# Table building over four PSUM banks with a paired split, earlier reload of the final phase's rows, and early Sqrt table loads

A Trainium2 kernel in raw Bass, reviewed for correctness before it was run.

## The reference

~~~python
import numpy as np
import jax
import jax.numpy as jnp
def _softmax(x, axis=-1):
    return jax.nn.softmax(x, axis=axis)
def _gelu(x):
    return jax.nn.gelu(x, approximate=True)
def _silu(x):
    return jax.nn.silu(x)
def _sigmoid(x):
    return jax.nn.sigmoid(x)
def _layernorm(x, axis=-1, eps=1e-05):
    m = jnp.mean(x, axis=axis, keepdims=True)
    v = jnp.var(x, axis=axis, keepdims=True)
    return (x - m) / jnp.sqrt(v + eps)
def _scatter_add(tgt, idx, src, axis=0):
    return tgt.at[idx].add(src)
def _segment_sum(src, seg, n):
    return jax.ops.segment_sum(src, seg, n)
kernel_name = 'mk_gnn_resnorm_d2_gnn_r32_351ebc'
def setup_inputs(seed: int=0):
    np.random.seed(seed)
    _w = jnp.asarray
    def _rec_inputs():
        import jax
        import jax.numpy as jnp
        _gk = jax.random.key(seed)
        x = -0.000202 + 1 * jax.random.normal(jax.random.fold_in(_gk, 1), (3125, 128), jnp.float32)
        src = jax.random.randint(jax.random.fold_in(_gk, 2), (100000,), 0, 3125, jnp.int32)
        dst = jax.random.randint(jax.random.fold_in(_gk, 3), (100000,), 0, 3125, jnp.int32)
        _o = jnp.argsort(dst, stable=True)
        src = src[_o]
        dst = dst[_o]
        return (x, src, dst)
    x, src, dst = _rec_inputs()
    def _L0_gnn_setup():
        import jax, jax.numpy as jnp
        import numpy as np
        D = 128
        STEPS = 2
        N = 50000
        E = 15625
        def _mlp2(h, W1, b1, W2, b2):
            return jax.nn.relu(h @ W1 + b1) @ W2 + b2
        key = jax.random.key(seed)
        ks = jax.random.split(key, 16)
        s = 1.0 / np.sqrt(2 * D)
        t = 1.0 / np.sqrt(D)
        inp = {'x': jax.random.normal(ks[0], (N, D), dtype=jnp.float32), 'edge_index': jax.random.randint(ks[1], (2, E), 0, N, dtype=jnp.int64), 'msg_W1': jax.random.uniform(ks[2], (2 * D, D), jnp.float32, -s, s), 'msg_b1': jnp.zeros((D,), jnp.float32), 'msg_W2': jax.random.uniform(ks[3], (D, D), jnp.float32, -t, t), 'msg_b2': jnp.zeros((D,), jnp.float32), 'upd_W1': jax.random.uniform(ks[4], (2 * D, D), jnp.float32, -s, s), 'upd_b1': jnp.zeros((D,), jnp.float32), 'upd_W2': jax.random.uniform(ks[5], (D, D), jnp.float32, -t, t), 'upd_b2': jnp.zeros((D,), jnp.float32), 'att_W1': jax.random.uniform(ks[6], (2 * D, D), jnp.float32, -s, s), 'att_b1': jnp.zeros((D,), jnp.float32), 'att_W2': jax.random.uniform(ks[7], (D, 1), jnp.float32, -t, t), 'att_b2': jnp.zeros((1,), jnp.float32), 'glb_W': jax.random.uniform(ks[8], (D, D), jnp.float32, -t, t), 'glb_b': jnp.zeros((D,), jnp.float32)}
        return inp
    _L0_gnn_all = _L0_gnn_setup()
    _L0_gnn_in = {k: v for k, v in _L0_gnn_all.items() if k in ('msg_W1', 'msg_b1', 'msg_W2', 'msg_b2', 'upd_W1', 'upd_b1', 'upd_W2', 'upd_b2', 'att_W1', 'att_b1', 'att_W2', 'att_b2', 'glb_W', 'glb_b')}
    del _L0_gnn_all
    def _L1_gnn_setup():
        import jax, jax.numpy as jnp
        import numpy as np
        N_NODES = 50000
        N_EDGES = 25000
        D_IN = 128
        D_OUT = 128
        key = jax.random.key(seed)
        ks = jax.random.split(key, 12)
        sc_in = 1.0 / np.sqrt(D_IN)
        sc_out = 1.0 / np.sqrt(D_OUT)
        return {'feature': jax.random.normal(ks[0], (N_NODES, D_IN), dtype=jnp.float32), 'Wq': jax.random.uniform(ks[1], (D_IN, D_OUT), jnp.float32, -sc_in, sc_in), 'bq': jax.random.uniform(ks[2], (D_OUT,), jnp.float32, -sc_in, sc_in), 'Wk': jax.random.uniform(ks[3], (D_IN, D_OUT), jnp.float32, -sc_in, sc_in), 'bk': jax.random.uniform(ks[4], (D_OUT,), jnp.float32, -sc_in, sc_in), 'Wv': jax.random.uniform(ks[5], (D_IN, D_OUT), jnp.float32, -sc_in, sc_in), 'bv': jax.random.uniform(ks[6], (D_OUT,), jnp.float32, -sc_in, sc_in), 'Wl': jax.random.uniform(ks[7], (D_OUT, D_OUT), jnp.float32, -sc_out, sc_out), 'bl': jax.random.uniform(ks[8], (D_OUT,), jnp.float32, -sc_out, sc_out), 'src': jax.random.randint(ks[9], (N_EDGES,), 0, N_NODES, dtype=jnp.int32), 'dst': jax.random.randint(ks[10], (N_EDGES,), 0, N_NODES, dtype=jnp.int32)}
    _L1_gnn_all = _L1_gnn_setup()
    _L1_gnn_in = {k: v for k, v in _L1_gnn_all.items() if k in ('Wq', 'bq', 'Wk', 'bk', 'Wv', 'bv', 'Wl', 'bl')}
    del _L1_gnn_all
    return {'x': x, 'src': src, 'dst': dst, 'L0_gnn_msg_W1': _L0_gnn_in['msg_W1'], 'L0_gnn_msg_b1': _L0_gnn_in['msg_b1'], 'L0_gnn_msg_W2': _L0_gnn_in['msg_W2'], 'L0_gnn_msg_b2': _L0_gnn_in['msg_b2'], 'L0_gnn_upd_W1': _L0_gnn_in['upd_W1'], 'L0_gnn_upd_b1': _L0_gnn_in['upd_b1'], 'L0_gnn_upd_W2': _L0_gnn_in['upd_W2'], 'L0_gnn_upd_b2': _L0_gnn_in['upd_b2'], 'L0_gnn_att_W1': _L0_gnn_in['att_W1'], 'L0_gnn_att_b1': _L0_gnn_in['att_b1'], 'L0_gnn_att_W2': _L0_gnn_in['att_W2'], 'L0_gnn_att_b2': _L0_gnn_in['att_b2'], 'L0_gnn_glb_W': _L0_gnn_in['glb_W'], 'L0_gnn_glb_b': _L0_gnn_in['glb_b'], 'L1_gnn_Wq': _L1_gnn_in['Wq'], 'L1_gnn_bq': _L1_gnn_in['bq'], 'L1_gnn_Wk': _L1_gnn_in['Wk'], 'L1_gnn_bk': _L1_gnn_in['bk'], 'L1_gnn_Wv': _L1_gnn_in['Wv'], 'L1_gnn_bv': _L1_gnn_in['bv'], 'L1_gnn_Wl': _L1_gnn_in['Wl'], 'L1_gnn_bl': _L1_gnn_in['bl']}
def reference(x, src, dst, L0_gnn_msg_W1, L0_gnn_msg_b1, L0_gnn_msg_W2, L0_gnn_msg_b2, L0_gnn_upd_W1, L0_gnn_upd_b1, L0_gnn_upd_W2, L0_gnn_upd_b2, L0_gnn_att_W1, L0_gnn_att_b1, L0_gnn_att_W2, L0_gnn_att_b2, L0_gnn_glb_W, L0_gnn_glb_b, L1_gnn_Wq, L1_gnn_bq, L1_gnn_Wk, L1_gnn_bk, L1_gnn_Wv, L1_gnn_bv, L1_gnn_Wl, L1_gnn_bl):
    import jax
    import jax.numpy as jnp
    def _L0_gnn_ref(x, edge_index, msg_W1, msg_b1, msg_W2, msg_b2, upd_W1, upd_b1, upd_W2, upd_b2, att_W1, att_b1, att_W2, att_b2, glb_W, glb_b):
        import jax, jax.numpy as jnp
        import numpy as np
        D = 128
        STEPS = 2
        N = 50000
        E = 15625
        def _mlp2(h, W1, b1, W2, b2):
            return jax.nn.relu(h @ W1 + b1) @ W2 + b2
        num_nodes = x.shape[0]
        src, dst = (edge_index[0], edge_index[1])
        global_repr = jax.nn.relu(jnp.mean(x, axis=0, keepdims=True) @ glb_W + glb_b)
        h = x
        for _ in range(STEPS):
            edge_feat = jnp.concatenate([h[src], h[dst]], axis=-1)
            messages = _mlp2(edge_feat, msg_W1, msg_b1, msg_W2, msg_b2)
            att = jax.nn.sigmoid(_mlp2(edge_feat, att_W1, att_b1, att_W2, att_b2))
            weighted = messages * att
            aggregated = jax.ops.segment_sum(weighted, dst, num_segments=num_nodes)
            combined = jnp.concatenate([h, aggregated], axis=-1)
            new_h = _mlp2(combined, upd_W1, upd_b1, upd_W2, upd_b2)
            h = new_h + h + global_repr
        return h
    def _L1_gnn_ref(feature, Wq, bq, Wk, bk, Wv, bv, Wl, bl, src, dst):
        import jax, jax.numpy as jnp
        import numpy as np
        N_NODES = 50000
        N_EDGES = 25000
        D_IN = 128
        D_OUT = 128
        n = feature.shape[0]
        q = feature @ Wq + bq
        k = feature @ Wk + bk
        v = feature @ Wv + bv
        s = jnp.sum(q[dst] * k[src], axis=-1)
        m = jax.ops.segment_max(s, dst, num_segments=n)
        e = jnp.exp(s - m[dst])
        denom = jax.ops.segment_sum(e, dst, num_segments=n)
        w = e / denom[dst]
        agg = jax.ops.segment_sum(w[:, None] * v[src], dst, num_segments=n)
        deg = jax.ops.segment_sum(jnp.ones_like(s), dst, num_segments=n)
        v_out = jnp.where(deg[:, None] > 0, agg, v)
        return jax.nn.relu(v_out @ Wl + bl)
    edge_index = jnp.stack([src, dst])
    x = _layernorm(x + _L0_gnn_ref(x, edge_index, L0_gnn_msg_W1, L0_gnn_msg_b1, L0_gnn_msg_W2, L0_gnn_msg_b2, L0_gnn_upd_W1, L0_gnn_upd_b1, L0_gnn_upd_W2, L0_gnn_upd_b2, L0_gnn_att_W1, L0_gnn_att_b1, L0_gnn_att_W2, L0_gnn_att_b2, L0_gnn_glb_W, L0_gnn_glb_b), axis=-1)
    x = _layernorm(x + _L1_gnn_ref(x, L1_gnn_Wq, L1_gnn_bq, L1_gnn_Wk, L1_gnn_bk, L1_gnn_Wv, L1_gnn_bv, L1_gnn_Wl, L1_gnn_bl, src, dst), axis=-1)
    return x
_drawn_inputs = setup_inputs
def setup_inputs(seed=0):
    import zlib
    import numpy as np
    out = dict(_drawn_inputs(seed))
    spreads = {'L0_gnn_msg_b1': (0.0, 0.1),
     'L0_gnn_msg_b2': (0.0, 0.1),
     'L0_gnn_upd_b1': (0.0, 0.1),
     'L0_gnn_upd_b2': (0.0, 0.1),
     'L0_gnn_att_b1': (0.0, 0.8),
     'L0_gnn_glb_b': (0.0, 0.1)}
    factors = {'L0_gnn_glb_W': 8.0, 'L1_gnn_bq': 3.07, 'L1_gnn_bk': 8.0}
    for name, (base, spread) in spreads.items():
        noise = np.random.default_rng([zlib.crc32(name.encode()), seed]).standard_normal(out[name].shape)
        drawn = base * np.exp(spread * noise) if base else spread * noise
        out[name] = jnp.asarray(drawn.astype(out[name].dtype))
    for name, factor in factors.items():
        out[name] = (out[name] * factor).astype(out[name].dtype)
    return out
~~~

## The kernel before

This version passed the check below.

Parts that the change does not touch are left out, as marked.

~~~python
import concourse.bass as bass
import concourse.mybir as mybir
import numpy as np
from contextlib import ExitStack
F32, BF16, I32 = mybir.dt.float32, mybir.dt.bfloat16, mybir.dt.int32
ALU, ACT, AX = mybir.AluOpType, mybir.ActivationFunctionType, mybir.AxisListType
P = 128
N, E, D = 3125, 100000, 128
NT = 26
NPAD = NT * P
CH = NPAD // 8
TG = 8
NG = 98
BODIES = NG // 2
WIN = 42
PAIRS = TG // 2
LAYERS = 2
SLOTS = 4
ROUNDS = -(-(N + 1) // WIN)
BIG = 3.0e38
PIECE = CH // 4
EPS = 1e-5
def build(nc, x, idx, dst_pm, dst_gm, w, out):
    A_tab = nc.dram_tensor("A_tab", (NPAD, 2 * D), F32, kind="Internal").ap()
    B_tab = nc.dram_tensor("B_tab", (NPAD, 3 * 2 * D), BF16, kind="Internal").ap()
    X_tab = nc.dram_tensor("X_tab", (NPAD, D), F32, kind="Internal").ap()
    Q_tab = nc.dram_tensor("Q_tab", (NPAD, 3 * (D + 1)), BF16, kind="Internal").ap()
    with ExitStack() as ctx:
        def sb(name, shape, dt=F32):
            return ctx.enter_context(nc.sbuf_tensor(name, shape, dt))
        def pb(name, shape, dt=F32):
            return ctx.enter_context(nc.psum_tensor(name, shape, dt))
        def sem(name):
            return ctx.enter_context(nc.semaphore(name))
        def sems(name, *dims):
            if not dims:
                return sem(name)
            return [sems(f"{name}_{k}", *dims[1:]) for k in range(dims[0])]
        hT = sb("hT", [P, NPAD])
        xT = sb("xT", [P, NPAD])
        xN = sb("xN", [P, NT, D])
        acc = sb("acc", [P, 2, NPAD])
        mrun = sb("mrun", [P, NPAD])
        ident = sb("ident", [P, P])
        iota_w = sb("iota_w", [P, 3, WIN])
        ident16 = sb("ident16", [P, P], BF16)
        iota16 = sb("iota16", [P, 3 * WIN], BF16)
        rel16 = sb("rel16", [P, NG * TG], BF16)
        centre = sb("centre", [P, P])
        eps_c = sb("eps_c", [P, 1])
        dstI = sb("dstI", [P, NG * TG], I32)
        dst0 = sb("dst0", [P, NG * TG])
        dst_rel = sb("dst_rel", [P, NG * TG])
        rowsI = sb("rowsI", [NG, TG * P], I32)
        rmin = sb("rmin", [NG, 1])
        rmax = sb("rmax", [NG, 1])
        span = sb("span", [NG, 1])
        base0 = sb("base0", [1, NG])
        baseF = sb("baseF", [1, NG])
        baseI = sb("baseI", [1, NG], I32)
        spanm = sb("spanm", [1, 1])
        steps = sb("steps", [1, ROUNDS])
        within = sb("within", [1, ROUNDS])
        count = sb("count", [1, 1])
        roundsI = sb("roundsI", [1, 1], I32)
        wcat = sb("wcat", [P, 4 * D])
        b1parts = sb("b1parts", [P, 2 * D], BF16)
        ones16 = sb("ones16", [P, P], BF16)
        attw = sb("attw", [P, D])
        attb = sb("attb", [P, 1])
# ... lines 71 to 151 left out
        staged, tab_ps, a_copied, hi_done, res_done, mid_done, lo_done, a_out, b_out = (sems(n, 2) for n in (
            "staged", "tab_ps", "a_copied", "hi_done", "res_done", "mid_done", "lo_done", "a_out", "b_out"))
        idx_ld, win_ld = sems("idx_ld", 2), sems("win_ld", 2)
        gathered = sems("gathered", 2, PAIRS)
        oh_ready, ohp_ready, oht_ready, mask_ready = sems("oh_ready", 2), sems("ohp_ready", 2), sems("oht_ready", 2, 2), sem("mask_ready")
        picked, dotted = sems("picked", 2, PAIRS), sems("dotted", 2, PAIRS)
        added = sems("added", 2, PAIRS)
        wt_ready, ohw_ready, summed, sum_out, scat_done, merged = (sems(n, 2) for n in (
            "wt_ready", "ohw_ready", "summed", "sum_out", "scat_done", "merged"))
        u_lin, u_pre, u_relu, u_new, u_h = (sems(n, 2) for n in ("u_lin", "u_pre", "u_relu", "u_new", "u_h"))
        n_y, n_rows, n_mu, n_d, n_c, n_var, n_std, n_r, n_x1, n_turned, n_back, x_out = (sems(n, 2) for n in (
            "n_y", "n_rows", "n_mu", "n_d", "n_c", "n_var", "n_std", "n_r", "n_x1", "n_turned", "n_back", "x_out"))
        (s_spread, s_max, s_hi, s_mid, s_lo, s_me, s_mer, s_sub, s_mnew, s_diff, s_ed, s_scaled) = (
            sem(n) for n in ("s_spread", "s_max", "s_hi", "s_mid", "s_lo", "s_me", "s_mer", "s_sub",
                             "s_mnew", "s_diff", "s_ed", "s_scaled"))
        f_kept, f_sel, f_rows, f_winv, f_mul, x1_ld = (sems(n, 2) for n in (
            "f_kept", "f_sel", "f_rows", "f_winv", "f_mul", "x1_ld"))
        out_sem = sems("out_sem", 2)
        block = ctx.enter_context(nc.Block())
        LOADS = 27
        FULL, REST = N // P, N % P
        TB = NT // 2
        CB = NPAD // CH // 2
        GROUPS4 = list(range(0, NT, 4))
        def rounds(eng):
            eng.wait_ge(ready_all, 1)
            eng.nop(nofuse=True)
            return eng.value_load(roundsI[0:1, 0:1], min_val=1, max_val=ROUNDS)
        def window(eng, g):
            return eng.value_load(baseI[0:1, bass.ds(g, 1)], min_val=0, max_val=NPAD - WIN)
        def chunk(t, c):
            return t[:, bass.ds(c * CH, CH)]
        def group_tick(r, g):
            return r * NG + g + 1
        def ticks(p, body, g):
            return p * BODIES + body * (SLOTS // 2) + g // 2 + 1
        def pipeline(eng, p, step, tail):
            def one(body, g, prev=True, nxt=True):
                step(SLOTS * body + g, g % SLOTS, ticks(p, body, g), ticks(p, body, g - 1), ticks(p, body, g + 1), prev, nxt)
            one(0, 0, prev=False)
            with eng.Fori(0, (NG - 2) // SLOTS) as body:
                for g in range(1, SLOTS + 1):
                    one(body, g)
            last = NG - 1
            one(last // SLOTS, last % SLOTS, nxt=False)
            tail(last, last % SLOTS, ticks(p, 0, last))
        @block.sync
        def _(sp):
# ... lines 200 to 226 left out
            R = rounds(sp)
            def one_pass(p, win, tab):
                sp.wait_ge(base_ready, p + 1)
                sp.nop(nofuse=True)
                width = win.shape[2]
                def step(g, u, ticks):
                    if ticks is not None:
                        for q in range(PAIRS):
                            sp.wait_ge(gathered[u][q], ticks * 32)
                            sp.nop(nofuse=True)
                    sp.dma_start(idx_st[:, u, :], idx[bass.ds(g * P, P), :]).then_inc(idx_ld[u], 16)
                    row = window(sp, g)
                    if ticks is not None:
                        sp.wait_ge(picked[u][PAIRS - 1], ticks)
                        sp.nop(nofuse=True)
                    for k in range(3):
                        sp.dma_start(win[k * WIN:(k + 1) * WIN, u, :],
                                     tab[bass.ds(row, WIN), k * width:(k + 1) * width]).then_inc(win_ld[u], 16)
                step(0, 0, None)
                step(1, 1, None)
                with sp.Fori(1, BODIES) as j:
                    step(2 * j, 0, p * BODIES + j)
                    step(2 * j + 1, 1, p * BODIES + j)
            def store_tables(q, rows, parts, parts_n):
                with sp.Fori(0, TB) as b:
                    for u in range(2):
                        n = q * TB + b + 1
                        at = bass.ds((2 * b + u) * P, P)
                        if rows is not None:
                            sp.wait_ge(a_copied[u], n)
                            sp.nop(nofuse=True)
                            sp.dma_start(rows[at, :], tabA[:, u, :]).then_inc(a_out[u], 16)
                        sp.wait_ge(lo_done[u], n)
                        sp.nop(nofuse=True)
                        sp.dma_start(parts[at, :].rearrange("p (k d) -> p k d", k=3),
                                     tabB[:, u, :, 0:parts_n]).then_inc(b_out[u], 16)
                for u in range(2):
                    sp.wait_ge(b_out[u], (q + 1) * (TB * 16) + 16)
                    sp.nop(nofuse=True)
            with sp.Fori(0, LAYERS) as l:
                store_tables(l, A_tab, B_tab, 2 * D)
                with sp.Fori(0, R) as r:
                    one_pass(l * R + r, bwin, B_tab)
            def rows_of(tab, c):
                return tab[bass.ds(c * CH, CH), :].rearrange("(k p) d -> p k d", k=4)
            with sp.Fori(0, CB) as b:
                for u in range(2):
                    sp.wait_ge(n_x1[u], b + 1)
                    sp.nop(nofuse=True)
                    sp.dma_start(rows_of(X_tab, 2 * b + u), outn[:, u, :, :]).then_inc(x_out[u], 16)
            store_tables(LAYERS, None, Q_tab, D + 1)
            with sp.Fori(0, R) as r:
                one_pass(LAYERS * R + r, qwin, Q_tab)
            def load_x1(c, u):
                sp.dma_start(x1n[:, u, :, :], rows_of(X_tab, c)).then_inc(x1_ld[u], 16)
            def store_out(c, u, n, known):
                sp.wait_ge(n_x1[u], n)
                sp.nop(nofuse=True)
                for k in range(4):
                    m = PIECE if known is None else min(PIECE, N - known * CH - k * PIECE)
                    if m > 0:
                        at = c * CH + k * PIECE
                        rows = bass.ds(at, PIECE) if known is None else slice(at, at + m)
                        sp.dma_start(out[rows, :], outn[0:m, u, k, :]).then_inc(out_sem[u], 16)
            for u in range(2):
                sp.wait_ge(x_out[u], CB * 16 + 16)
                sp.nop(nofuse=True)
                load_x1(u, u)
            with sp.Fori(0, CB - 1) as b:
                for u in range(2):
                    store_out(2 * b + u, u, CB + b + 1, None)
                    load_x1(2 * b + u + 2, u)
            for u in range(2):
                store_out(2 * (CB - 1) + u, u, 2 * CB, 2 * (CB - 1) + u)
            for u in range(2):
                pieces = sum(min(4, max(0, -(-(N - c * CH) // PIECE))) for c in range(u, 2 * CB, 2))
                sp.wait_ge(out_sem[u], 64 + 16 * pieces)
                sp.nop(nofuse=True)
        @block.gpsimd
        def _(pool):
            nc.gpsimd.memset(ident[:, :], 0.0).then_inc(ident_done, 1)
            nc.gpsimd.iota(iota_w[:, :, :], pattern=[[0, 3], [1, WIN]], base=0, channel_multiplier=0,
                           allow_small_or_imprecise_dtypes=True).then_inc(ident_done, 1)
            nc.gpsimd.iota(steps[:, :], pattern=[[WIN, ROUNDS]], base=0, channel_multiplier=0,
# ... lines 311 to 315 left out
            R = rounds(pool)
            def wait_for_table(q):
                for u in range(2):
                    pool.wait_ge(a_out[u], (q + 1) * (TB * 16) + 16)
                    pool.nop(nofuse=True)
            def fetch(u, t, row, tab):
                nc.gpsimd.indirect_dma_start(
                    row, None, tab,
                    bass.IndirectOffsetOnAxis(ap=idx_st[:, u, t:t + 1], axis=0)).then_inc(gathered[u][t // 2], 16)
            def gather_a(p):
                with pool.Fori(0, BODIES) as j:
                    n = p * BODIES + j + 1
                    for u in range(2):
                        pool.wait_ge(idx_ld[u], n * 16)
                        pool.nop(nofuse=True)
                        for t in range(TG):
                            if t % 2 == 0:
                                pool.wait_ge(added[u][t // 2], n)
                                pool.nop(nofuse=True)
                            fetch(u, t, arow[:, u, t, :], A_tab)
# ... lines 336 to 366 left out
        @block.scalar
        def _(act):
            for k, first in enumerate(GROUPS4):
                m = min(4, NT - first)
                act.wait_ge(xt_ps, k + 1)
                act.nop(nofuse=True)
                nc.scalar.copy(xT[:, first * P:(first + m) * P], bank[k % 2][:, 0:m * P]).then_inc(xt_done, 1)
            act.wait_ge(setup_pe, 3)
            act.nop(nofuse=True)
            nc.scalar.activation(col(GH), bank[3][:, 0:1], ACT.Relu, bias=col(GLB)).then_inc(setup_act, 1)
            R = rounds(act)
            def tables(q, width, b_at, with_rows):
                def stage_tile(b, u):
                    nc.scalar.copy(stage[:, u, :], hT[:, bass.ds((2 * b + u) * P, P)]).then_inc(staged[u], 1)
                def body(b, nxt):
                    n = q * TB + b + 1
                    for u in range(2):
                        act.wait_ge(tab_ps[u], n)
                        act.nop(nofuse=True)
                        if with_rows:
                            act.wait_ge(a_out[u], n * 16)
                            act.nop(nofuse=True)
                            nc.scalar.copy(tabA[:, u, :], bank[u][:, 0:2 * D]).then_inc(a_copied[u], 1)
                        act.wait_ge(b_out[u], n * 16)
                        act.nop(nofuse=True)
                        nc.scalar.copy(tabB[:, u, 0, 0:width], bank[u][:, b_at:b_at + width]).then_inc(hi_done[u], 1)
                        if nxt:
                            stage_tile(b + 1, u)
                for u in range(2):
                    stage_tile(0, u)
                with act.Fori(0, TB - 1) as b:
                    body(b, True)
                body(TB - 1, False)
            def transposed(u, n, masked):
                act.wait_ge(ohp_ready[u], n)
                act.nop(nofuse=True)
                for h in range(2):
                    part = slice(h * 512, (h + 1) * 512)
                    nc.scalar.copy(oht[:, u, part], ohp[u][0:3 * WIN, part]).then_inc(oht_ready[u][h], 1)
                if masked:
                    nc.scalar.activation(mask[:, u, :], ohp[u][0:WIN, :], ACT.Copy, scale=BIG / 2, bias=-BIG / 2
                                         ).then_inc(mask_ready, 1)
            def sums_out(u, n):
                act.wait_ge(summed[u], n + SLOTS // 2)
                act.nop(nofuse=True)
                nc.scalar.copy(ssum[:, u, :], scat[u][0:WIN, 0:D + 1]).then_inc(sum_out[u], 1)
            def message_pass(p):
                def step(g, s, n, m, k, prev, nxt):
                    u = s % 2
                    for q in range(PAIRS):
                        two = slice(2 * q, 2 * q + 2)
                        act.wait_ge(added[u][q], n + 1)
                        act.nop(nofuse=True)
                        nc.scalar.activation(relu[:, u, two, 0:D], pre[:, u, two, 0:D], ACT.Relu)
                        if q == PAIRS - 1 and prev:
                            sums_out(1 - u, m)
                    if nxt:
                        transposed(1 - u, k, False)
                    act.wait_ge(dotted[u][PAIRS - 1], n)
                    act.nop(nofuse=True)
                    nc.scalar.activation(wt[:, u, :], lg[:, u, :], ACT.Sigmoid, bias=attb[:, :]).then_inc(wt_ready[u], 1)
                transposed(0, ticks(p, 0, 0), False)
                pipeline(act, p, step, lambda g, s, n: sums_out(s % 2, n))
            def update(l):
                with act.Fori(0, CB) as b:
                    n = l * CB + b + 1
                    for u in range(2):
                        act.wait_ge(u_pre[u], n)
                        act.nop(nofuse=True)
                        nc.scalar.activation(hid[:, u, :], t1[:, u, :], ACT.Relu, bias=col(UB1)).then_inc(u_relu[u], 1)
            with act.Fori(0, LAYERS) as l:
                act.wait_ge(u_h[1], l * CB + 1)
                act.nop(nofuse=True)
                tables(l, 2 * D, 2 * D, True)
                with act.Fori(0, R) as r:
                    message_pass(l * R + r)
                update(l)
            def norm(q):
                for u in range(2):
                    act.wait_ge(n_var[u], q)
                    act.nop(nofuse=True)
                    nc.scalar.activation(ystd[:, u, :], yvar[:, u, :], ACT.Sqrt, scale=1.0 / D,
                                         bias=eps_c[0:PIECE, :]).then_inc(n_std[u], 1)
            with act.Fori(0, CB) as b:
                for u in range(2):
                    act.wait_ge(n_rows[u], b + 1)
                    act.nop(nofuse=True)
                    nc.scalar.copy(yc[:, u, :, :], rows_ps[u]).then_inc(n_d[u], 1)
                norm(b + 1)
                for u in range(2):
                    act.wait_ge(n_turned[u], b + 1)
                    act.nop(nofuse=True)
                    nc.scalar.copy(chunk(hT, 2 * b + u), bank[2 + u][:, 0:CH]).then_inc(n_back[u], 1)
            for u in range(2):
                act.wait_ge(n_back[u], CB + 1)
                act.nop(nofuse=True)
            tables(LAYERS, D + 1, 0, False)
            def attention_pass(p, r):
                def step(g, s, n, m, k, prev, nxt):
                    u = s % 2
                    a = group_tick(r, g)
                    if nxt:
                        transposed(1 - u, k, True)
                    if prev:
                        sums_out(1 - u, m)
                    act.wait_ge(s_sub, a)
                    act.nop(nofuse=True)
                    nc.scalar.activation(wt[:, u, :], sm[:, :], ACT.Exp).then_inc(wt_ready[u], 1)
                    act.wait_ge(s_diff, a)
                    act.nop(nofuse=True)
                    nc.scalar.activation(ed[:, u, :, :], diff[:, :, :], ACT.Exp).then_inc(s_ed, 1)
                transposed(0, ticks(p, 0, 0), True)
                pipeline(act, p, step, lambda g, s, n: sums_out(s % 2, n))
            with act.Fori(0, R) as r:
                attention_pass(LAYERS * R + r, r)
            with act.Fori(0, CB) as b:
                norm(CB + b + 1)
        @block.vector
        def _(v):
            v_ = nc.vector
            def three_parts(parts, whole, rest, part, ticks):
                v_.tensor_copy(part[0], whole).then_inc(setup_dve, 1)
                v.wait_ge(setup_dve, ticks + 1)
                v.nop(nofuse=True)
                v_.tensor_scalar(parts[:, :], part[0], ident[:, 0:1], None, ALU.mult)
                v_.tensor_tensor(rest, whole, part[0], ALU.subtract).then_inc(setup_dve, 1)
                v.wait_ge(setup_dve, ticks + 2)
                v.nop(nofuse=True)
                v_.tensor_copy(part[1], rest).then_inc(setup_dve, 1)
                v.wait_ge(setup_dve, ticks + 3)
                v.nop(nofuse=True)
                v_.scalar_tensor_tensor(out=parts[:, :], in0=part[1], scalar=ident[:, 1:2], in1=parts[:, :],
                                        op0=ALU.mult, op1=ALU.add)
                v_.tensor_tensor(part[2], rest, part[1], ALU.subtract).then_inc(setup_dve, 1)
                v.wait_ge(setup_dve, ticks + 4)
                v.nop(nofuse=True)
                v_.scalar_tensor_tensor(out=parts[:, :], in0=part[2], scalar=ident[:, 2:3], in1=parts[:, :],
                                        op0=ALU.mult, op1=ALU.add).then_inc(setup_dve, 1)
            v_.memset(xN[:, FULL:NT, :], 0.0).then_inc(const_done, 1)
            v_.memset(ones16[:, :], 1.0)
            v_.memset(eps_c[:, :], EPS)
            v_.memset(relu[:, :, :, D:D + 1], 1.0).then_inc(const_done, 1)
            for s in (added[0] + added[1], res_done):
                for one in s:
                    v.sem_inc(one, 1)
            for u in range(2):
                v.sem_inc(summed[u], SLOTS // 2)
                v.sem_inc(n_back[u], 1)
            v.wait_ge(loaded, 16 * LOADS)
            v.nop(nofuse=True)
            v_.tensor_reduce(rmin[:, :], rowsI[:, :], AX.X, ALU.min).then_inc(setup_dve, 1)
            v_.tensor_reduce(rmax[:, :], rowsI[:, :], AX.X, ALU.max).then_inc(setup_dve, 1)
            v.wait_ge(setup_dve, 2)
            v.nop(nofuse=True)
            v_.tensor_tensor(span[:, :], rmax[:, :], rmin[:, :], ALU.subtract).then_inc(setup_dve, 1)
            v.wait_ge(setup_pe, 1)
            v.nop(nofuse=True)
            v_.tensor_copy(base0[:, :], bank[2][0:1, 0:NG])
            v_.tensor_reduce(spanm[:, :], bank[2][0:1, NG:2 * NG], AX.X, ALU.max).then_inc(setup_dve, 1)
            v_.tensor_tensor(dst0[:, :].rearrange("p (g t) -> p g t", t=TG),
                             dstI[:, :].rearrange("p (g t) -> p g t", t=TG),
                             bank[2][:, 2 * NG:3 * NG].unsqueeze(2).to_broadcast([P, NG, TG]), ALU.subtract)
            v.wait_ge(setup_dve, 4)
            v.nop(nofuse=True)
# ... lines 531 to 537 left out
            v.nop(nofuse=True)
            v_.reduce_sum(count[:, :], within[:, :], AX.X).then_inc(setup_dve, 1)
            v.wait_ge(setup_dve, 6)
            v.nop(nofuse=True)
            v_.tensor_copy(roundsI[:, :], count[:, :]).then_inc(ready_all, 1)
            v.wait_ge(setup_pe, 2)
            v.nop(nofuse=True)
# ... lines 545 to 550 left out
            for k, first in enumerate(GROUPS4):
                m = min(4, NT - first)
                v.wait_ge(xt_done, k + 1)
                v.nop(nofuse=True)
                v_.tensor_copy(hT[:, first * P:(first + m) * P], xT[:, first * P:(first + m) * P])
            v_.reduce_sum(col(SUMX), xT[:, 0:N], AX.X).then_inc(setup_dve, 1)
            v.wait_ge(setup_dve, 13)
# ... lines 558 to 560 left out
            v.nop(nofuse=True)
            v_.tensor_copy(msg_upd[:, :], bank[3][:, 3 * P:4 * P]).then_inc(u_h[0], 1)
            v_.tensor_tensor(gcol[:, :], col(GH), col(UB2), ALU.add).then_inc(u_h[1], 1)
            v_.tensor_copy(Wqk[:, :], bank[4][:, 2 * P:3 * P + 1])
            v_.tensor_copy(Wvl[:, :], bank[5][:, 0:D])
            v_.tensor_tensor(t1[:, 0, 0:D], bvl[:, :], bank[5][:, 2 * P + 1:3 * P + 1], ALU.add).then_inc(setup_dve, 1)
            v.wait_ge(setup_dve, 15)
            v.nop(nofuse=True)
            v_.tensor_scalar(bvl[:, :], t1[:, 0, 0:D], ident[:, 0:1], None, ALU.mult)
            three_parts(qk_parts, bank[5][:, P:2 * P + 1], t2[:, 0, 0:D + 1], [junk[:, k, :] for k in range(3)], 15)
            R = rounds(v)
            def split(q, width, b_at):
                with v.Fori(0, TB) as b:
                    n = q * TB + b + 1
                    for u in range(2):
                        v.wait_ge(hi_done[u], n)
                        v.nop(nofuse=True)
                        v_.tensor_tensor(res[:, u, 0:width], bank[u][:, b_at:b_at + width], tabB[:, u, 0, 0:width],
                                         ALU.subtract).then_inc(res_done[u], 1)
                        v.wait_ge(res_done[u], n + 1)
                        v.nop(nofuse=True)
                        v_.tensor_copy(tabB[:, u, 1, 0:width], res[:, u, 0:width]).then_inc(mid_done[u], 1)
                        v.wait_ge(mid_done[u], n)
                        v.nop(nofuse=True)
                        v_.tensor_tensor(tabB[:, u, 2, 0:width], res[:, u, 0:width], tabB[:, u, 1, 0:width],
                                         ALU.subtract).then_inc(lo_done[u], 1)
            def write_base():
                v_.tensor_scalar(baseI[:, :], baseF[:, :], float(NPAD - WIN), None, ALU.min).then_inc(base_ready, 1)
            def all_rounds(l, one_pass):
                t0 = l * (2 * R + 1)
                v_.tensor_copy(baseF[:, :], base0[:, :])
                v_.tensor_copy(dst_rel[:, :], dst0[:, :]).then_inc(moved, 1)
                v.wait_ge(moved, t0 + 1)
                v.nop(nofuse=True)
                with v.Fori(0, R) as r:
                    v_.tensor_copy(rel16[:, :], dst_rel[:, :]).then_inc(moved, 1)
                    write_base()
                    v.wait_ge(moved, t0 + 2 * r + 2)
# ... lines 599 to 604 left out
            def one_hot(g, u):
                rel = rel16[:, bass.ds(g * TG, TG)].unsqueeze(2).to_broadcast([P, TG, 3 * WIN])
                nodes = iota16[:, :].unsqueeze(1).to_broadcast([P, TG, 3 * WIN])
                v_.tensor_tensor(oh[:, u, :, :], nodes, rel,
# ... lines 609 to 615 left out
            def message_pass(p):
                def add(u, n, q):
# ... lines 618 to 621 left out
                    v_.tensor_tensor(pre[:, u, 2 * q:2 * q + 2, :], arow[:, u, 2 * q:2 * q + 2, :], bg[q],
                                     ALU.add).then_inc(added[u][q], 1)
                def dot(u, n, q):
                    v.wait_ge(added[u][q], n + 1)
                    v.nop(nofuse=True)
                    for t in (2 * q, 2 * q + 1):
# ... lines 628 to 631 left out
                def merge(row, u, n):
                    v.wait_ge(scat_done[u], n)
                    v.nop(nofuse=True)
                    at = acc[:, :, bass.ds(row, WIN)]
                    v_.tensor_tensor(at, at, sc_sum[u], ALU.add).then_inc(merged[u], 1)
                def step(g, s, n, m, k, prev, nxt):
                    u = s % 2
                    add(u, n, 0)
# ... lines 640 to 714 left out
            def attention_pass(p, r):
# ... lines 716 to 727 left out
                def node_max(u, n, a):
# ... lines 729 to 740 left out
                    v_.tensor_tensor(m3[:, 1:2], mloc[:, :], m3[:, 0:1], ALU.subtract)
                    v_.tensor_tensor(mres[:, :], mloc[:, :], m3[:, 0:1], ALU.subtract).then_inc(s_mid, 1)
                    v.wait_ge(s_mid, a)
                    v.nop(nofuse=True)
                    v_.tensor_tensor(m3[:, 2:3], mres[:, :], m3[:, 1:2], ALU.subtract).then_inc(s_lo, 1)
                def less_max(u, a):
                    v.wait_ge(s_me, a)
# ... lines 748 to 750 left out
                    v.nop(nofuse=True)
                    v_.tensor_tensor(sm[:, :], lg[:, u, :], me[:, :], ALU.subtract).then_inc(s_sub, 1)
                def merge_max(row, a, prev):
                    old = mrun[:, bass.ds(row, WIN)]
# ... lines 755 to 760 left out
                    v_.tensor_tensor(diff[:, 0, :], old, mnew[:, :], ALU.subtract)
                    v_.tensor_tensor(diff[:, 1, :], sc_max, mnew[:, :], ALU.subtract).then_inc(s_diff, 1)
                def merge(row, u, n, a):
                    at = acc[:, :, bass.ds(row, WIN)]
# ... lines 765 to 772 left out
                    v.nop(nofuse=True)
                    v_.tensor_tensor(at, newsc[:, :, :], oldsc[:, :, :], ALU.add).then_inc(merged[u], 1)
                def step(g, s, n, m, k, prev, nxt):
                    u = s % 2
                    a = group_tick(r, g)
# ... lines 778 to 811 left out
            def select(b):
                for u in range(2):
                    v_.scalar_tensor_tensor(out=t1[:, u, :], in0=acc[:, 1, bass.ds((2 * b + u) * CH, CH)], scalar=0.0,
                                            in1=chunk(hT, 2 * b + u), op0=ALU.is_le, op1=ALU.mult).then_inc(f_kept[u], 1)
                    v_.scalar_tensor_tensor(out=t2[:, u, :], in0=acc[:, 1, bass.ds((2 * b + u) * CH, CH)], scalar=0.0,
                                            in1=acc[:, 1, bass.ds((2 * b + u) * CH, CH)], op0=ALU.is_le, op1=ALU.add)
                    v.wait_ge(f_kept[u], b + 1)
                    v.nop(nofuse=True)
                    v_.tensor_tensor(t1[:, u, :], t1[:, u, :], acc[:, 0, bass.ds((2 * b + u) * CH, CH)], ALU.add
                                     ).then_inc(f_sel[u], 1)
            def last_phase(b, nxt):
                n = b + 1
                for u in range(2):
# ... lines 825 to 848 left out
                for u in range(2):
                    v.wait_ge(n_mu[u], n)
                    v.nop(nofuse=True)
                    v_.tensor_tensor(yc[:, u, :, :], x1n[:, u, :, :], ymean[:, u, :].unsqueeze(2).to_broadcast([PIECE, 4, D]),
                                     ALU.subtract).then_inc(n_c[u], 1)
                for u in range(2):
                    v.wait_ge(n_c[u], n)
                    v.nop(nofuse=True)
                    v.wait_ge(out_sem[u], n * 64)
# ... lines 858 to 864 left out
        def _(pe):
# ... lines 866 to 890 left out
                    ins = tr(bank[k % 2][:, (t - first) * P:(t - first + 1) * P], xN[:, t, :], ident[:, :])
                ins.then_inc(xt_ps, 1)
            pe.wait_ge(setup_dve, 14)
            pe.nop(nofuse=True)
            mm(bank[3][:, 3 * P:4 * P], msgW2T[:, :], updW1[:, 1, :], start=True, stop=True)
            mm(bank[4][:, 2 * P:3 * P + 1], WqT[:, :], WkTb[:, :], start=True, stop=True)
            mm(bank[5][:, 0:D], WvT[:, :], Wl[:, :], start=True, stop=True)
            mm(bank[5][:, P:2 * P + 1], col(BQ).to_broadcast([P, P]), WkTb[:, :], start=True, stop=True)
            mm(bank[5][:, 2 * P + 1:3 * P + 1], col(BV).to_broadcast([P, P]), Wl[:, :], start=True, stop=True)
            mm(bank[3][:, 0:1], glbW[:, :], col(SUMX), start=True, stop=True).then_inc(setup_pe, 1)
            R = rounds(pe)
            def tables(q, product):
                with pe.Fori(0, TB) as b:
                    n = q * TB + b + 1
                    for u in range(2):
                        pe.wait_ge(staged[u], n)
                        pe.nop(nofuse=True)
                        pe.wait_ge(res_done[u], n)
                        pe.nop(nofuse=True)
                        product(u).then_inc(tab_ps[u], 1)
            def message_rows(u):
                mm(bank[u], stage[:, u, :], wcat[:, :], start=True, stop=False)
                return mm(bank[u][:, 2 * D:4 * D], ones16[:, :], b1parts[:, :], start=False, stop=True)
            def query_rows(u):
                mm(bank[u][:, 0:D + 1], stage[:, u, :], Wqk[:, :], start=True, stop=False)
                return mm(bank[u][:, 0:D + 1], ones16[:, :], qk_parts[:, :], start=False, stop=True)
            def turn(u, n):
                pe.wait_ge(oh_ready[u], n)
                pe.nop(nofuse=True)
                for t in range(TG):
                    ins = tr(ohp[u][0:3 * WIN, t * P:(t + 1) * P], oh[:, u, t, :], ident16[:, :])
                ins.then_inc(ohp_ready[u], 1)
            def pick(u, q, into, win, width):
                for t in (2 * q, 2 * q + 1):
                    at = (t % 2) * 2 * D
                    ins = mm(into[:, at:at + width], oht[:, u, t * P:(t + 1) * P], win[:, u, :], start=True, stop=True)
                return ins
            def scatter(u, n, rows, part):
                if part[0] == 0:
                    pe.wait_ge(ohw_ready[u], n)
                    pe.nop(nofuse=True)
                for t in part:
                    ins = mm(scat[u][0:WIN, 0:D + 1], ohw[:, u, t, :], rows[:, t, :], start=(t == 0), stop=(t == TG - 1))
                if part[-1] == TG - 1:
                    ins.then_inc(summed[u], 1)
            def turn_sums(u, n):
# ... lines 937 to 941 left out
            def message_pass(p):
                def rows(u, n, m, q):
# ... lines 944 to 947 left out
                    pe.nop(nofuse=True)
                    pe.wait_ge(added[1 - u][q], m + 1)
                    pe.nop(nofuse=True)
                    pick(u, q, bank[q], bwin, 2 * D).then_inc(picked[u][q], 1)
                def step(g, s, n, m, k, prev, nxt):
                    u = s % 2
                    before = relu[:, 1 - u, :, :]
# ... lines 955 to 966 left out
            def update(l):
                pe.wait_ge(merged[1], (l + 1) * (R * BODIES))
                pe.nop(nofuse=True)
                with pe.Fori(0, CB) as b:
                    n = l * CB + b + 1
                    for u in range(2):
                        at = bass.ds((2 * b + u) * CH, CH)
                        mm(bank[u][:, 0:CH], updW1[:, 0, :], hT[:, at], start=True, stop=False)
                        mm(bank[u][:, 0:CH], msg_upd[:, :], acc[:, 0, at], start=False, stop=True).then_inc(u_lin[u], 1)
                    for u in range(2):
                        pe.wait_ge(u_relu[u], n)
# ... lines 978 to 1005 left out
            def attention_pass(p, r):
# ... lines 1007 to 1016 left out
                def spread(u, n, q):
# ... lines 1018 to 1021 left out
                    return ins
                def step(g, s, n, m, k, prev, nxt):
                    u = s % 2
                    a = group_tick(r, g)
# ... lines 1026 to 1065 left out
_GNN = ("msg_W1", "msg_b1", "msg_W2", "msg_b2", "upd_W1", "upd_b1", "upd_W2", "upd_b2",
        "att_W1", "att_b1", "att_W2", "att_b2", "glb_W", "glb_b")
_ATT = ("Wq", "bq", "Wk", "bk", "Wv", "bv", "Wl", "bl")
def kernel(**inputs):
# ... lines 1070 to 1086 left out
    aps = {n: nc.dram_tensor(f"in_{n}", a.shape, mybir.dt.from_np(a.dtype), kind="ExternalInput").ap()
           for n, a in arrays.items()}
    out = nc.dram_tensor("out_0", (N, D), F32, kind="ExternalOutput").ap()
# ... lines 1090 to 1093 left out
~~~

## The change

The three table-building passes are restructured so that TensorE rotates over PSUM banks 0 to 3 instead of 0 and 1 and can run two tiles per slot ahead of the residual computation. VectorE splits tiles in pairs, so the two slots' dependent steps interleave and no longer wait on one another one by one. In the final phase SyncE reloads each `x1n` slot as soon as its last reader, the centring subtraction, has finished, before the output store. A dummy Sqrt on ScalarE at the top of each norm trip moves the activation table load out of the critical chain.

~~~diff
--- before.py
+++ after.py
@@ -46,8 +46,9 @@
         ident16 = sb("ident16", [P, P], BF16)
         iota16 = sb("iota16", [P, 3 * WIN], BF16)
         rel16 = sb("rel16", [P, NG * TG], BF16)
         centre = sb("centre", [P, P])
+        unused = sb("unused", [P, 1])
         eps_c = sb("eps_c", [P, 1])
         dstI = sb("dstI", [P, NG * TG], I32)
         dst0 = sb("dst0", [P, NG * TG])
         dst_rel = sb("dst_rel", [P, NG * TG])
@@ -170,8 +171,9 @@
         block = ctx.enter_context(nc.Block())
         LOADS = 27
         FULL, REST = N // P, N % P
         TB = NT // 2
+        TL = (TB - 1) // 2
         CB = NPAD // CH // 2
         GROUPS4 = list(range(0, NT, 4))
         def rounds(eng):
             eng.wait_ge(ready_all, 1)
@@ -180,8 +182,14 @@
         def window(eng, g):
             return eng.value_load(baseI[0:1, bass.ds(g, 1)], min_val=0, max_val=NPAD - WIN)
         def chunk(t, c):
             return t[:, bass.ds(c * CH, CH)]
+        def table_loop(eng, q, part):
+            def some(b, count):
+                part([(4 * b + w, w, w % 2, q * TB + 2 * b + w // 2 + 1) for w in range(count)])
+            with eng.Fori(0, TL) as b:
+                some(b, 4)
+            some(TL, 2)
         def group_tick(r, g):
             return r * NG + g + 1
         def ticks(p, body, g):
             return p * BODIES + body * (SLOTS // 2) + g // 2 + 1
@@ -247,20 +255,20 @@
                 with sp.Fori(1, BODIES) as j:
                     step(2 * j, 0, p * BODIES + j)
                     step(2 * j + 1, 1, p * BODIES + j)
             def store_tables(q, rows, parts, parts_n):
-                with sp.Fori(0, TB) as b:
-                    for u in range(2):
-                        n = q * TB + b + 1
-                        at = bass.ds((2 * b + u) * P, P)
+                def store(tiles):
+                    for tile, w, u, n in tiles:
+                        at = bass.ds(tile * P, P)
                         if rows is not None:
                             sp.wait_ge(a_copied[u], n)
                             sp.nop(nofuse=True)
                             sp.dma_start(rows[at, :], tabA[:, u, :]).then_inc(a_out[u], 16)
                         sp.wait_ge(lo_done[u], n)
                         sp.nop(nofuse=True)
                         sp.dma_start(parts[at, :].rearrange("p (k d) -> p k d", k=3),
                                      tabB[:, u, :, 0:parts_n]).then_inc(b_out[u], 16)
+                table_loop(sp, q, store)
                 for u in range(2):
                     sp.wait_ge(b_out[u], (q + 1) * (TB * 16) + 16)
                     sp.nop(nofuse=True)
             with sp.Fori(0, LAYERS) as l:
@@ -293,10 +301,13 @@
                 sp.nop(nofuse=True)
                 load_x1(u, u)
             with sp.Fori(0, CB - 1) as b:
                 for u in range(2):
+                    sp.wait_ge(n_c[u], b + 1)
+                    sp.nop(nofuse=True)
+                    load_x1(2 * b + u + 2, u)
+                for u in range(2):
                     store_out(2 * b + u, u, CB + b + 1, None)
-                    load_x1(2 * b + u + 2, u)
             for u in range(2):
                 store_out(2 * (CB - 1) + u, u, 2 * CB, 2 * (CB - 1) + u)
             for u in range(2):
                 pieces = sum(min(4, max(0, -(-(N - c * CH) // PIECE))) for c in range(u, 2 * CB, 2))
@@ -375,29 +386,26 @@
             act.nop(nofuse=True)
             nc.scalar.activation(col(GH), bank[3][:, 0:1], ACT.Relu, bias=col(GLB)).then_inc(setup_act, 1)
             R = rounds(act)
             def tables(q, width, b_at, with_rows):
-                def stage_tile(b, u):
-                    nc.scalar.copy(stage[:, u, :], hT[:, bass.ds((2 * b + u) * P, P)]).then_inc(staged[u], 1)
-                def body(b, nxt):
-                    n = q * TB + b + 1
-                    for u in range(2):
+                def stage_tile(tile, u):
+                    nc.scalar.copy(stage[:, u, :], hT[:, bass.ds(tile * P, P)]).then_inc(staged[u], 1)
+                def copies(tiles):
+                    for tile, w, u, n in tiles:
                         act.wait_ge(tab_ps[u], n)
                         act.nop(nofuse=True)
                         if with_rows:
                             act.wait_ge(a_out[u], n * 16)
                             act.nop(nofuse=True)
-                            nc.scalar.copy(tabA[:, u, :], bank[u][:, 0:2 * D]).then_inc(a_copied[u], 1)
+                            nc.scalar.copy(tabA[:, u, :], bank[w][:, 0:2 * D]).then_inc(a_copied[u], 1)
                         act.wait_ge(b_out[u], n * 16)
                         act.nop(nofuse=True)
-                        nc.scalar.copy(tabB[:, u, 0, 0:width], bank[u][:, b_at:b_at + width]).then_inc(hi_done[u], 1)
-                        if nxt:
-                            stage_tile(b + 1, u)
-                for u in range(2):
-                    stage_tile(0, u)
-                with act.Fori(0, TB - 1) as b:
-                    body(b, True)
-                body(TB - 1, False)
+                        nc.scalar.copy(tabB[:, u, 0, 0:width], bank[w][:, b_at:b_at + width]).then_inc(hi_done[u], 1)
+                        if len(tiles) == 4:
+                            stage_tile(tile + 2, u)
+                for u in range(2):
+                    stage_tile(u, u)
+                table_loop(act, q, copies)
             def transposed(u, n, masked):
                 act.wait_ge(ohp_ready[u], n)
                 act.nop(nofuse=True)
                 for h in range(2):
@@ -440,15 +448,18 @@
                 tables(l, 2 * D, 2 * D, True)
                 with act.Fori(0, R) as r:
                     message_pass(l * R + r)
                 update(l)
+            def load_sqrt():
+                nc.scalar.activation(unused[:, :], eps_c[:, :], ACT.Sqrt)
             def norm(q):
                 for u in range(2):
                     act.wait_ge(n_var[u], q)
                     act.nop(nofuse=True)
                     nc.scalar.activation(ystd[:, u, :], yvar[:, u, :], ACT.Sqrt, scale=1.0 / D,
                                          bias=eps_c[0:PIECE, :]).then_inc(n_std[u], 1)
             with act.Fori(0, CB) as b:
+                load_sqrt()
                 for u in range(2):
                     act.wait_ge(n_rows[u], b + 1)
                     act.nop(nofuse=True)
                     nc.scalar.copy(yc[:, u, :, :], rows_ps[u]).then_inc(n_d[u], 1)
@@ -479,8 +490,9 @@
                 pipeline(act, p, step, lambda g, s, n: sums_out(s % 2, n))
             with act.Fori(0, R) as r:
                 attention_pass(LAYERS * R + r, r)
             with act.Fori(0, CB) as b:
+                load_sqrt()
                 norm(CB + b + 1)
         @block.vector
         def _(v):
             v_ = nc.vector
@@ -505,9 +517,9 @@
             v_.memset(xN[:, FULL:NT, :], 0.0).then_inc(const_done, 1)
             v_.memset(ones16[:, :], 1.0)
             v_.memset(eps_c[:, :], EPS)
             v_.memset(relu[:, :, :, D:D + 1], 1.0).then_inc(const_done, 1)
-            for s in (added[0] + added[1], res_done):
+            for s in (added[0] + added[1], res_done, res_done):
                 for one in s:
                     v.sem_inc(one, 1)
             for u in range(2):
                 v.sem_inc(summed[u], SLOTS // 2)
@@ -569,22 +581,28 @@
             v_.tensor_scalar(bvl[:, :], t1[:, 0, 0:D], ident[:, 0:1], None, ALU.mult)
             three_parts(qk_parts, bank[5][:, P:2 * P + 1], t2[:, 0, 0:D + 1], [junk[:, k, :] for k in range(3)], 15)
             R = rounds(v)
             def split(q, width, b_at):
-                with v.Fori(0, TB) as b:
-                    n = q * TB + b + 1
-                    for u in range(2):
-                        v.wait_ge(hi_done[u], n)
-                        v.nop(nofuse=True)
-                        v_.tensor_tensor(res[:, u, 0:width], bank[u][:, b_at:b_at + width], tabB[:, u, 0, 0:width],
-                                         ALU.subtract).then_inc(res_done[u], 1)
-                        v.wait_ge(res_done[u], n + 1)
-                        v.nop(nofuse=True)
-                        v_.tensor_copy(tabB[:, u, 1, 0:width], res[:, u, 0:width]).then_inc(mid_done[u], 1)
-                        v.wait_ge(mid_done[u], n)
-                        v.nop(nofuse=True)
-                        v_.tensor_tensor(tabB[:, u, 2, 0:width], res[:, u, 0:width], tabB[:, u, 1, 0:width],
-                                         ALU.subtract).then_inc(lo_done[u], 1)
+                def rest(tiles):
+                    for pair in (tiles[0:2], tiles[2:4]):
+                        for tile, w, u, n in pair:
+                            v.wait_ge(hi_done[u], n)
+                            v.nop(nofuse=True)
+                            v_.tensor_tensor(res[:, u, 0:width], bank[w][:, b_at:b_at + width], tabB[:, u, 0, 0:width],
+                                             ALU.subtract).then_inc(res_done[u], 1)
+                        for tile, w, u, n in pair:
+                            v.wait_ge(res_done[u], n + 2)
+                            v.nop(nofuse=True)
+                            v_.tensor_copy(tabB[:, u, 1, 0:width], res[:, u, 0:width]).then_inc(mid_done[u], 1)
+                        for tile, w, u, n in pair:
+                            v.wait_ge(mid_done[u], n)
+                            v.nop(nofuse=True)
+                            v_.tensor_tensor(tabB[:, u, 2, 0:width], res[:, u, 0:width], tabB[:, u, 1, 0:width],
+                                             ALU.subtract).then_inc(lo_done[u], 1)
+                        for tile, w, u, n in pair:
+                            v.wait_ge(lo_done[u], n)
+                            v.nop(nofuse=True)
+                table_loop(v, q, rest)
             def write_base():
                 v_.tensor_scalar(baseI[:, :], baseF[:, :], float(NPAD - WIN), None, ALU.min).then_inc(base_ready, 1)
             def all_rounds(l, one_pass):
                 t0 = l * (2 * R + 1)
@@ -899,22 +917,22 @@
             mm(bank[5][:, 2 * P + 1:3 * P + 1], col(BV).to_broadcast([P, P]), Wl[:, :], start=True, stop=True)
             mm(bank[3][:, 0:1], glbW[:, :], col(SUMX), start=True, stop=True).then_inc(setup_pe, 1)
             R = rounds(pe)
             def tables(q, product):
-                with pe.Fori(0, TB) as b:
-                    n = q * TB + b + 1
-                    for u in range(2):
+                def products(tiles):
+                    for tile, w, u, n in tiles:
                         pe.wait_ge(staged[u], n)
                         pe.nop(nofuse=True)
                         pe.wait_ge(res_done[u], n)
                         pe.nop(nofuse=True)
-                        product(u).then_inc(tab_ps[u], 1)
-            def message_rows(u):
-                mm(bank[u], stage[:, u, :], wcat[:, :], start=True, stop=False)
-                return mm(bank[u][:, 2 * D:4 * D], ones16[:, :], b1parts[:, :], start=False, stop=True)
-            def query_rows(u):
-                mm(bank[u][:, 0:D + 1], stage[:, u, :], Wqk[:, :], start=True, stop=False)
-                return mm(bank[u][:, 0:D + 1], ones16[:, :], qk_parts[:, :], start=False, stop=True)
+                        product(w, u).then_inc(tab_ps[u], 1)
+                table_loop(pe, q, products)
+            def message_rows(w, u):
+                mm(bank[w], stage[:, u, :], wcat[:, :], start=True, stop=False)
+                return mm(bank[w][:, 2 * D:4 * D], ones16[:, :], b1parts[:, :], start=False, stop=True)
+            def query_rows(w, u):
+                mm(bank[w][:, 0:D + 1], stage[:, u, :], Wqk[:, :], start=True, stop=False)
+                return mm(bank[w][:, 0:D + 1], ones16[:, :], qk_parts[:, :], start=False, stop=True)
             def turn(u, n):
                 pe.wait_ge(oh_ready[u], n)
                 pe.nop(nofuse=True)
                 for t in range(TG):
~~~

## The check

The check is the build for the chip, then a run in the instruction-level simulator with its race detector on. The run must end, and the outputs must be finite and agree with the reference within bounds. The ways it can end:

A. it passes
B. a data race: two accesses to the same memory (SBUF, PSUM or DRAM) that nothing orders, a PSUM bank conflict among them
C. a semaphore race: a wait that different increments can meet, or an increment or clear that is not ordered with a wait and can change what the wait sees
D. deadlock or hang: instructions wait on each other for ever, whether the build finds the cycle, the simulator stops, or the run times out
E. NaN or inf turns up in an output or on the way
F. wrong values: finite, but they differ from the reference by more than the check allows
G. a read of memory that was never written or still holds another tile's data, or an access out of bounds
H. the build refuses the kernel: no space, an operand or instruction that the hardware rules do not allow, or a check of the builder such as low-precision accumulation
I. the chip stops the program with an error

## The review, before the run

**Trip arithmetic.** `NT` = 26, `TB` = 13, `TL` = 6. `table_loop` covers tiles 0..23 in six trips of four, then tiles 24 and 25 with `some(TL, 2)`. Tile 24 gets w = 0 and n = q*13 + 13, so each slot still sees n = 1..13 per pass. In the tail `tiles[2:4]` is empty, which is harmless. Staging runs only when `len(tiles) == 4`: two initial tiles plus 2..25 gives 13 `staged` increments per slot. The highest column reached is 25*128 + 128 = 3328 = `NPAD`.

**PSUM banks inside a pass.** A bank returns after four tiles, which is n + 2 in the same slot. `res_done` now starts at 2, because the list names it twice, so PE's `pe.wait_ge(res_done[u], n)` means n - 2 residuals are done. That is the bank's previous occupant. ScalarE's two reads of the bank precede `hi_done`, which precedes the residual, so both readers are covered. VectorE's own wait moved to `n + 2` to match. At q = 1 the count starts at 15, the first residual makes 16, and n + 2 = 16.

**Banks 2 and 3 on entry.**
- q = 0: setup readers of `bank[2]` and `bank[3]` on VectorE come before the `gcol` instruction that raises `u_h[1]`. ScalarE waits for that before staging, and PE waits on `staged`.
- q = 1: `u_h[1]` must reach 5, after the four update trips.
- q = 2: ScalarE waits `n_back[u]` at `CB + 1`, and it is itself the reader of `bank[2 + u]`.

**Banks on exit.** The first `pick` needs a loaded window. SyncE loads windows only after the full `b_out` wait, and each store waited for `lo_done`. The Trainium skill's "PSUM — Partial Sum Buffer" calls for guarding by bank, and these chains do so.

**SBUF slots.** `stage[:, u, :]` is rewritten after `tab_ps[u]`. `tabA` and `tabB` are rewritten after `a_out` and `b_out` at n*16, so one store per semaphore is in flight. `res` is protected by the explicit `lo_done` waits and also through `b_out` to `hi_done`.

**Deadlock.** `lo_done[0]` now needs `hi_done[1]` of the same pair. That needs slot 1's stores from the previous pair, which SyncE issued earlier. There is no cycle.

**Reload of `x1n`.** VectorE waits `n_c[u]` at b + 1 itself, so the count starts at zero in this phase and SyncE's `b + 1` is correct. The increment sits on the subtraction that reads `x1n`. Nothing shown reads it afterwards, although the common tail of the norm is hidden. Loads cover c = 2..7, one per slot in flight. The stores still meet `out_sem` at n*64. VectorE's wait on the reload no longer implies `n_x1`. The later `yc` overwrite should still be safe through the mean step (`n_mu`), which is issued after the previous trip's scaling.

**`load_sqrt`.** `eps_c` is filled on all 128 partitions long before. The default bias is already used by the Exp calls. `unused` is never read, and its four bytes per partition are unlikely to exhaust SBUF.

This is the place that deserves the least trust. In the second norm loop, successive writes of `unused` have only ScalarE program order between them: the `n_var` waits in that trip need not follow the earlier dummy write. It is a write after a write on one in-order engine, with no reader. A strict detector could object, but the final bytes cannot differ. In the first loop, `n_d` to `n_var` orders them.

**Numerics.** Products, residual splitting and output arithmetic are unchanged. `start=True` begins each new bank group.

Chances: A 0.68, B 0.17, C 0.03, D 0.03, E 0.01, F 0.03, G 0.02, H 0.02, I 0.01.

Forecast: A.

## The result

The version failed with a data race.

~~~text
RaceCondition: Single-core race (core 0)
WRITE(unused) without proper synchronization with prior op WRITE(unused) which is Activation instruction #2417, but this WRITE is only synchronized with Activation instructions through #2416.
Prior Instruction I-1787 : ACT Activation out=[dt.float32@unused_set:[[1, 128], [1, 1]]] in=[dt.float32@eps_c_set:[[1, 128], [1, 1]], 0, 1, 0] func=ActivationFunctionType.Sqrt 
Current Instruction I-1787 : ACT Activation out=[dt.float32@unused_set:[[1, 128], [1, 1]]] in=[dt.float32@eps_c_set:[[1, 128], [1, 1]], 0, 1, 0] func=ActivationFunctionType.Sqrt 
~~~

## The repair

A later version passed the same check. Against the failing version:

~~~diff
--- before.py
+++ after.py
@@ -485,18 +485,20 @@
                     nc.scalar.activation(wt[:, u, :], sm[:, :], ACT.Exp).then_inc(wt_ready[u], 1)
                     act.wait_ge(s_diff, a)
                     act.nop(nofuse=True)
                     nc.scalar.activation(ed[:, u, :, :], diff[:, :, :], ACT.Exp).then_inc(s_ed, 1)
                 transposed(0, ticks(p, 0, 0), True)
                 pipeline(act, p, step, lambda g, s, n: sums_out(s % 2, n))
             with act.Fori(0, R) as r:
                 attention_pass(LAYERS * R + r, r)
             with act.Fori(0, CB) as b:
+                act.wait_ge(n_std[1], CB + b)
+                act.nop(nofuse=True)
                 load_sqrt()
                 norm(CB + b + 1)
         @block.vector
         def _(v):
             v_ = nc.vector
             def three_parts(parts, whole, rest, part, ticks):
                 v_.tensor_copy(part[0], whole).then_inc(setup_dve, 1)
                 v.wait_ge(setup_dve, ticks + 1)
                 v.nop(nofuse=True)
~~~

## Why

**The fault.** `load_sqrt` writes `unused` with no increment:

`nc.scalar.activation(unused[:, :], eps_c[:, :], ACT.Sqrt)`

It stands at the top of two loops of `CB` = 4 trips. The tool names I-1787 as both prior and current instruction, so two trips of one loop collide. Counting ScalarE's instructions, which are all printed, shows which loop:

- Setup: 7 copies and one Relu, 8.
- Message tables: 26 stagings, 26 `tabA` copies and 26 `tabB` copies, 78 per layer, 156.
- Message pass: per group 4 Relus, 2 `oht` copies, 1 `ssum` copy and 1 Sigmoid. That is 8 × 98 = 784, and 1568 for two layers with one round each.
- Updates: 8 per layer, 16.
- First norm loop: 1 dummy, 2 copies, 2 Sqrts and 2 copies, 7 × 4 = 28.
- Query tables: 52.
- Attention pass: 2 copies, 1 mask, 1 `ssum` copy and 2 Exps, 6 × 98 = 588.

The sum is 2416. So #2416 is the attention pass's last `ssum` copy, and #2417 is the dummy in trip 0 of the second norm loop. The count assumes numbering from 1, no number given to waits, nops and value loads, and R = 1; none of this is printed, and it is inferred from the exact match.

**Order of events.**
1. Trip 0 issues #2417.
2. `norm(CB + 1)` waits for `n_var[0]` and `n_var[1]` at 5 and issues its two Sqrts, which raise `n_std`.
3. Trip 1 issues the dummy again.

Between the two dummies ScalarE's only waits are those on `n_var`. In this loop ScalarE signals nothing but `n_std`. It does that after the `n_var[0]` wait, so that wait cannot follow #2417. By the message, the `n_var[1]` wait does not reach it either. VectorE's chain knows ScalarE only up to the attention pass, #2416. The two writes therefore have program order alone, which the detector does not accept.

Later trips have the same shape: the newest `n_std` that VectorE can have seen belongs to the trip before, ahead of the dummy in question (not run).

**Why the first loop is clean.** There the `yc` copies follow the dummy and raise `n_d` before `norm` waits on `n_var`. VectorE's link from `n_d` to `n_var` is in lines left out. The failing run passed that loop without an error, and the later version leaves it alone and passes.

**The repair.** `act.wait_ge(n_std[1], CB + b)` is met when the slot-1 Sqrt of the previous norm call has completed. `n_std[1]` rises once per call, so it is 4 after the first loop and 4 + b before trip b. That Sqrt comes after the previous dummy on the same engine, so its completion covers the dummy. The increments come earlier in ScalarE's own program, so the wait adds no cycle. This is real ordering and not a masked report. The `nop` beside it follows the kernel's usual pattern after a wait.

At b = 0 the wait covers a pair that raised no error in the failing run. The bank rotation, the paired split and the `x1n` reload have nothing to do with the fault. The repair does not touch them, and the later version passes with them.

**Not settled.** No run shows whether one `load_sqrt()` before the second loop would do. It would leave a single dummy write after the attention pass, with no repeated one to order (not run). What the wait costs in time is not shown.

## On a chip

Only the checker objects, as far as the code shows: both writes store the square root of the same `eps_c`, and nothing reads `unused`, so either order leaves the same bytes. The Trainium skill's "PSUM — Partial Sum Buffer" also calls ScalarE's queue strict FIFO, but no chip run of this kernel is shown.

## The review in hindsight

The review named the cause and chose another letter. It put least trust in the right loop and wrote that "the `n_var` waits in that trip need not follow the earlier dummy write". It also rightly took the first loop to be ordered through `n_d` and `n_var`.

The step that went wrong is "A strict detector could object, but the final bytes cannot differ." That weighs the result, while the check includes a race detector that looks at ordering. It was left unchecked whether this kernel relies on program order for repeated accesses on one engine.

The printed code points the other way. VectorE waits on its own `res_done` (`v.wait_ge(res_done[u], n + 2)`), `mid_done` and `lo_done`. ScalarE waits on its own `n_back` (`act.wait_ge(n_back[u], CB + 1)`). Such waits would be idle if program order on one engine were enough, though they guard reads of fresh data and the reuse of `res`, and so do not by themselves settle a write after a write.

Listing ScalarE's increments in the second loop would have come close to closing the question. The only one is `n_std`: slot 0's follows the `n_var[0]` wait, slot 1's follows both `n_var` waits, and ScalarE waits on neither before the next dummy. What remains is whether VectorE raises `n_var[1]` without waiting for `n_std[0]`; those lines are left out, though the printed steps of that phase take both slots in turn. That makes a missing edge likely and not a mere possibility, and B at 0.17 was too low.

## What to carry to other kernels

A write to a scratch tile that nobody reads is still an access the race detector follows; in a loop, off TensorE, it needs an order against its own previous trip. When a helper is called from two loops, trace each one separately: here the first had a semaphore round trip after the dummy and the second had none before the next dummy. Off TensorE, program order on one engine did not count as synchronisation in this check, so look, ahead of the next write, for an explicit drain or for a wait that must be met, directly or through the waits and increments of other engines, by an increment attached to the earlier write or to a later engine instruction of that engine.
